# Retimed first-sweep schedule: second graph's lag, layer-1 term and rope/causal/expert setup steps, PE keep-warm counts

A Trainium2 kernel in raw Bass, reviewed for correctness before it was run.

## The reference

~~~python
import numpy as np
import jax
import jax.numpy as jnp
def _softmax(x, axis=-1):
    return jax.nn.softmax(x, axis=axis)
def _gelu(x):
    return jax.nn.gelu(x, approximate=True)
def _silu(x):
    return jax.nn.silu(x)
def _sigmoid(x):
    return jax.nn.sigmoid(x)
def _layernorm(x, axis=-1, eps=1e-05):
    m = jnp.mean(x, axis=axis, keepdims=True)
    v = jnp.var(x, axis=axis, keepdims=True)
    return (x - m) / jnp.sqrt(v + eps)
def _scatter_add(tgt, idx, src, axis=0):
    return tgt.at[idx].add(src)
def _segment_sum(src, seg, n):
    return jax.ops.segment_sum(src, seg, n)
kernel_name = 'mk_xattn_ffn_d1_seqx_r8_9eff33'
def setup_inputs(seed: int=0):
    np.random.seed(seed)
    _w = jnp.asarray
    def _rec_inputs():
        import jax
        import jax.numpy as jnp
        _rk = jax.random.key(seed)
        x = 0.01048 + 0.1018 * jax.random.normal(jax.random.fold_in(_rk, 1), (4, 256, 256), jnp.float32)
        _lenS = 256 - jax.random.randint(jax.random.fold_in(_rk, 7), (4,), 0, max(1, 256 // 4) + 1, jnp.int32)
        _lenS2 = 256 - jax.random.randint(jax.random.fold_in(_rk, 8), (4,), 0, max(1, 256 // 4) + 1, jnp.int32)
        _ctx_512P = jax.random.normal(jax.random.fold_in(_rk, 11), (4, 16, 64), jnp.float32)
        _ctx_512c = jax.random.dirichlet(jax.random.fold_in(_rk, 511), 0.3 * jnp.ones((16,), jnp.float32), (4, 256))
        _ctx_512t = jnp.einsum('bsk,bkd->bsd', _ctx_512c, _ctx_512P)
        _ctx_512t = _ctx_512t * jax.lax.rsqrt(jnp.mean(jnp.square(_ctx_512t)) + 1e-12) * 0.953939
        ctx_512 = -0.000292821 + 1.00034 * (_ctx_512t + 0.3 * jax.random.normal(jax.random.fold_in(_rk, 611), (4, 256, 64), jnp.float32))
        return (x, ctx_512)
    x, ctx_512 = _rec_inputs()
    def _L0_xattn_setup():
        import jax, jax.numpy as jnp
        import numpy as np
        LRELU_ALPHA = 0.2
        MASK_VAL = -10000000000.0
        B, N, F_IN = (4, 256, 64)
        H, F_OUT = (8, 32)
        F_HID = H * F_OUT
        def gat_layer(x, adj, W, a_self, a_neigh, b):
            feat = jnp.einsum('nf,hfo->hno', x, W)
            attn_self = jnp.einsum('hno,ho->hn', feat, a_self)
            attn_neigh = jnp.einsum('hno,ho->hn', feat, a_neigh)
            e = attn_self[:, :, None] + attn_neigh[:, None, :]
            e = jax.nn.leaky_relu(e, LRELU_ALPHA)
            e = e + MASK_VAL * (1.0 - adj)[None, :, :]
            alpha = jax.nn.softmax(e, axis=-1)
            out = jnp.einsum('hnm,hmo->hno', alpha, feat) + b[:, None, :]
            out = jnp.transpose(out, (1, 0, 2)).reshape(out.shape[1], -1)
            return jax.nn.elu(out)
        key = jax.random.key(seed)
        ks = jax.random.split(key, 10)
        feats = jax.random.normal(ks[0], (B, N, F_IN), dtype=jnp.float32)
        a = (jax.random.uniform(ks[1], (B, N, N)) < 0.01).astype(jnp.float32)
        adj = jnp.maximum(a, jnp.eye(N, dtype=jnp.float32)[None])
        s0 = 1.0 / np.sqrt(F_IN)
        s1 = 1.0 / np.sqrt(F_HID)
        return {'feats': feats, 'adj': adj, 'W0': jax.random.normal(ks[2], (H, F_IN, F_OUT), dtype=jnp.float32) * s0, 'a_self0': jax.random.normal(ks[3], (H, F_OUT), dtype=jnp.float32) * 0.1, 'a_neigh0': jax.random.normal(ks[4], (H, F_OUT), dtype=jnp.float32) * 0.1, 'b0': jnp.zeros((H, F_OUT), dtype=jnp.float32), 'W1': jax.random.normal(ks[5], (H, F_HID, F_OUT), dtype=jnp.float32) * s1, 'a_self1': jax.random.normal(ks[6], (H, F_OUT), dtype=jnp.float32) * 0.1, 'a_neigh1': jax.random.normal(ks[7], (H, F_OUT), dtype=jnp.float32) * 0.1, 'b1': jnp.zeros((H, F_OUT), dtype=jnp.float32)}
    _L0_xattn_all = _L0_xattn_setup()
    _L0_xattn_in = {k: v for k, v in _L0_xattn_all.items() if k in ('W0', 'a_self0', 'a_neigh0', 'b0', 'W1', 'a_self1', 'a_neigh1', 'b1')}
    del _L0_xattn_all
    def _L0_ffn_setup():
        import jax, jax.numpy as jnp
        import numpy as np
        ROPE_THETA = 1000000.0
        TOP_K = 2
        def rmsnorm(x, w, eps=1e-06):
            xf = x.astype(jnp.float32)
            n = jax.lax.rsqrt(jnp.mean(xf * xf, axis=-1, keepdims=True) + eps)
            return (xf * n).astype(x.dtype) * w
        def rope_tables(seq_len, head_dim):
            freqs = 1.0 / ROPE_THETA ** (jnp.arange(0, head_dim, 2, dtype=jnp.float32) / head_dim)
            t = jnp.arange(seq_len, dtype=jnp.float32)
            f = jnp.outer(t, freqs)
            return (jnp.cos(f), jnp.sin(f))
        def apply_rope(x, cos, sin):
            half = x.shape[-1] // 2
            x1, x2 = (x[..., :half], x[..., half:])
            c = cos[None, None]
            s = sin[None, None]
            return jnp.concatenate([x1 * c - x2 * s, x2 * c + x1 * s], axis=-1)
        key = jax.random.key(seed)
        ks = jax.random.split(key, 8)
        B, S, D = (2, 256, 256)
        Hq, Hkv, hd = (16, 4, 128)
        E, I = (8, 176)
        sc = 0.02
        return {'hidden': jax.random.normal(ks[0], (B, S, D), jnp.float32), 'attn_norm_w': jnp.ones((D,), jnp.float32), 'q_w': jax.random.normal(ks[1], (Hq * hd, D), jnp.float32) * sc, 'k_w': jax.random.normal(ks[2], (Hkv * hd, D), jnp.float32) * sc, 'v_w': jax.random.normal(ks[3], (Hkv * hd, D), jnp.float32) * sc, 'o_w': jax.random.normal(ks[4], (D, Hq * hd), jnp.float32) * sc, 'q_norm_w': jnp.ones((hd,), jnp.float32), 'k_norm_w': jnp.ones((hd,), jnp.float32), 'ffn_norm_w': jnp.ones((D,), jnp.float32), 'gate_w': jax.random.normal(ks[5], (E, D), jnp.float32) * sc, 'wg': jax.random.normal(ks[6], (E, I, D), jnp.float32) * sc, 'wu': jax.random.normal(ks[7], (E, I, D), jnp.float32) * sc, 'wd': jax.random.normal(jax.random.fold_in(key, 99), (E, D, I), jnp.float32) * sc}
    _L0_ffn_all = _L0_ffn_setup()
    _L0_ffn_in = {k: v for k, v in _L0_ffn_all.items() if k in ('attn_norm_w', 'q_w', 'k_w', 'v_w', 'o_w', 'q_norm_w', 'k_norm_w', 'ffn_norm_w', 'gate_w', 'wg', 'wu', 'wd')}
    del _L0_ffn_all
    return {'x': x, 'ctx_512': ctx_512, 'L0_xattn_W0': _L0_xattn_in['W0'], 'L0_xattn_a_self0': _L0_xattn_in['a_self0'], 'L0_xattn_a_neigh0': _L0_xattn_in['a_neigh0'], 'L0_xattn_b0': _L0_xattn_in['b0'], 'L0_xattn_W1': _L0_xattn_in['W1'], 'L0_xattn_a_self1': _L0_xattn_in['a_self1'], 'L0_xattn_a_neigh1': _L0_xattn_in['a_neigh1'], 'L0_xattn_b1': _L0_xattn_in['b1'], 'L0_ffn_attn_norm_w': _L0_ffn_in['attn_norm_w'], 'L0_ffn_q_w': _L0_ffn_in['q_w'], 'L0_ffn_k_w': _L0_ffn_in['k_w'], 'L0_ffn_v_w': _L0_ffn_in['v_w'], 'L0_ffn_o_w': _L0_ffn_in['o_w'], 'L0_ffn_q_norm_w': _L0_ffn_in['q_norm_w'], 'L0_ffn_k_norm_w': _L0_ffn_in['k_norm_w'], 'L0_ffn_ffn_norm_w': _L0_ffn_in['ffn_norm_w'], 'L0_ffn_gate_w': _L0_ffn_in['gate_w'], 'L0_ffn_wg': _L0_ffn_in['wg'], 'L0_ffn_wu': _L0_ffn_in['wu'], 'L0_ffn_wd': _L0_ffn_in['wd']}
def reference(x, ctx_512, L0_xattn_W0, L0_xattn_a_self0, L0_xattn_a_neigh0, L0_xattn_b0, L0_xattn_W1, L0_xattn_a_self1, L0_xattn_a_neigh1, L0_xattn_b1, L0_ffn_attn_norm_w, L0_ffn_q_w, L0_ffn_k_w, L0_ffn_v_w, L0_ffn_o_w, L0_ffn_q_norm_w, L0_ffn_k_norm_w, L0_ffn_ffn_norm_w, L0_ffn_gate_w, L0_ffn_wg, L0_ffn_wu, L0_ffn_wd):
    import jax
    import jax.numpy as jnp
    def _L0_xattn_ref(feats, adj, W0, a_self0, a_neigh0, b0, W1, a_self1, a_neigh1, b1):
        import jax, jax.numpy as jnp
        import numpy as np
        LRELU_ALPHA = 0.2
        MASK_VAL = -10000000000.0
        B, N, F_IN = (4, 256, 64)
        H, F_OUT = (8, 32)
        F_HID = H * F_OUT
        def gat_layer(x, adj, W, a_self, a_neigh, b):
            feat = jnp.einsum('nf,hfo->hno', x, W)
            attn_self = jnp.einsum('hno,ho->hn', feat, a_self)
            attn_neigh = jnp.einsum('hno,ho->hn', feat, a_neigh)
            e = attn_self[:, :, None] + attn_neigh[:, None, :]
            e = jax.nn.leaky_relu(e, LRELU_ALPHA)
            e = e + MASK_VAL * (1.0 - adj)[None, :, :]
            alpha = jax.nn.softmax(e, axis=-1)
            out = jnp.einsum('hnm,hmo->hno', alpha, feat) + b[:, None, :]
            out = jnp.transpose(out, (1, 0, 2)).reshape(out.shape[1], -1)
            return jax.nn.elu(out)
        def per_graph(x, a):
            h = gat_layer(x, a, W0, a_self0, a_neigh0, b0)
            return gat_layer(h, a, W1, a_self1, a_neigh1, b1)
        return jax.vmap(per_graph)(feats, adj)
    def _L0_ffn_ref(hidden, attn_norm_w, q_w, k_w, v_w, o_w, q_norm_w, k_norm_w, ffn_norm_w, gate_w, wg, wu, wd):
        import jax, jax.numpy as jnp
        import numpy as np
        ROPE_THETA = 1000000.0
        TOP_K = 2
        def rmsnorm(x, w, eps=1e-06):
            xf = x.astype(jnp.float32)
            n = jax.lax.rsqrt(jnp.mean(xf * xf, axis=-1, keepdims=True) + eps)
            return (xf * n).astype(x.dtype) * w
        def rope_tables(seq_len, head_dim):
            freqs = 1.0 / ROPE_THETA ** (jnp.arange(0, head_dim, 2, dtype=jnp.float32) / head_dim)
            t = jnp.arange(seq_len, dtype=jnp.float32)
            f = jnp.outer(t, freqs)
            return (jnp.cos(f), jnp.sin(f))
        def apply_rope(x, cos, sin):
            half = x.shape[-1] // 2
            x1, x2 = (x[..., :half], x[..., half:])
            c = cos[None, None]
            s = sin[None, None]
            return jnp.concatenate([x1 * c - x2 * s, x2 * c + x1 * s], axis=-1)
        B, S, D = hidden.shape
        hd = q_norm_w.shape[0]
        Hq = q_w.shape[0] // hd
        Hkv = k_w.shape[0] // hd
        n_rep = Hq // Hkv
        h = rmsnorm(hidden, attn_norm_w)
        q = (h @ q_w.T).reshape(B, S, Hq, hd)
        k = (h @ k_w.T).reshape(B, S, Hkv, hd)
        v = (h @ v_w.T).reshape(B, S, Hkv, hd)
        q = rmsnorm(q, q_norm_w).transpose(0, 2, 1, 3)
        k = rmsnorm(k, k_norm_w).transpose(0, 2, 1, 3)
        v = v.transpose(0, 2, 1, 3)
        cos, sin = rope_tables(S, hd)
        q = apply_rope(q, cos, sin)
        k = apply_rope(k, cos, sin)
        k = jnp.repeat(k, n_rep, axis=1)
        v = jnp.repeat(v, n_rep, axis=1)
        scale = 1.0 / jnp.sqrt(jnp.float32(hd))
        scores = jnp.einsum('bhqd,bhkd->bhqk', q, k) * scale
        causal = jnp.tril(jnp.ones((S, S), bool))
        scores = jnp.where(causal[None, None], scores, jnp.finfo(scores.dtype).min)
        attn = jnp.einsum('bhqk,bhkd->bhqd', jax.nn.softmax(scores, axis=-1), v)
        attn = attn.transpose(0, 2, 1, 3).reshape(B, S, Hq * hd)
        hidden = hidden + attn @ o_w.T
        h2 = rmsnorm(hidden, ffn_norm_w)
        T = B * S
        E = gate_w.shape[0]
        tok = h2.reshape(T, D)
        probs = jax.nn.softmax(tok @ gate_w.T, axis=-1)
        topv, topi = jax.lax.top_k(probs, TOP_K)
        topw = topv / (jnp.sum(topv, axis=-1, keepdims=True) + 1e-09)
        combine = jnp.zeros((T, E), tok.dtype).at[jnp.arange(T)[:, None], topi].set(topw)
        eg = jnp.einsum('td,eid->eti', tok, wg)
        eu = jnp.einsum('td,eid->eti', tok, wu)
        eo = jnp.einsum('eti,edi->etd', jax.nn.silu(eg) * eu, wd)
        moe_out = jnp.einsum('te,etd->td', combine, eo).reshape(B, S, D)
        return hidden + moe_out
    x = x + _L0_xattn_ref(ctx_512, _layernorm(x, axis=-1), L0_xattn_W0, L0_xattn_a_self0, L0_xattn_a_neigh0, L0_xattn_b0, L0_xattn_W1, L0_xattn_a_self1, L0_xattn_a_neigh1, L0_xattn_b1)
    x = x + _L0_ffn_ref(_layernorm(x, axis=-1), L0_ffn_attn_norm_w, L0_ffn_q_w, L0_ffn_k_w, L0_ffn_v_w, L0_ffn_o_w, L0_ffn_q_norm_w, L0_ffn_k_norm_w, L0_ffn_ffn_norm_w, L0_ffn_gate_w, L0_ffn_wg, L0_ffn_wu, L0_ffn_wd)
    return x
_drawn_inputs = setup_inputs
def setup_inputs(seed=0):
    import zlib
    import numpy as np
    out = dict(_drawn_inputs(seed))
    spreads = {'L0_xattn_b0': (0.0, 0.1),
     'L0_xattn_b1': (0.0, 0.1),
     'L0_ffn_attn_norm_w': (1.0, 0.6),
     'L0_ffn_q_norm_w': (1.0, 0.6),
     'L0_ffn_k_norm_w': (1.0, 0.6),
     'L0_ffn_ffn_norm_w': (1.0, 0.6)}
    factors = {'L0_ffn_gate_w': 8.0, 'L0_ffn_wg': 8.0, 'L0_ffn_wu': 8.0, 'L0_ffn_wd': 8.0}
    for name, (base, spread) in spreads.items():
        noise = np.random.default_rng([zlib.crc32(name.encode()), seed]).standard_normal(out[name].shape)
        drawn = base * np.exp(spread * noise) if base else spread * noise
        out[name] = jnp.asarray(drawn.astype(out[name].dtype))
    for name, factor in factors.items():
        out[name] = (out[name] * factor).astype(out[name].dtype)
    return out
~~~

## The kernel before

This version passed the check below.

Parts that the change does not touch are left out, as marked.

~~~python
import concourse.bass as bass
from concourse import mybir
from contextlib import ExitStack
import math
import numpy as np
F32 = mybir.dt.float32
I32 = mybir.dt.int32
BF16 = mybir.dt.bfloat16
ALU = mybir.AluOpType
ACT = mybir.ActivationFunctionType
AX = mybir.AxisListType
P = 128
B, N, D = 4, 256, 256
T = N // P
KT = D // P
F_IN = 64
H, FO = 8, 32
FE = FO + 1
NP = 3
KZ = NP * 2 * H
HQ, HKV, HD = 16, 4, 128
G = HQ // HKV
E, I = 8, 176
EI = E * I
JT = EI // P
NU = 2 * T * 2
QU = (HQ + HKV) // G * T
LN_EPS, RMS_EPS = 1e-5, 1e-6
SCALE = float(HD) ** -0.5
MASKED = -1e30
MAGIC = 0x5F3759DF
C_ID = 0
C_PICK = C_ID + P
C_ONE = C_PICK + H
C_SELF = C_ONE + H
C_NEIGH = C_SELF + 1
C_TRI = C_NEIGH + 1
C_KEPT = C_TRI + E * E
C_COS = C_KEPT
C_SIN = C_COS + T * HD
C_CAUSAL = C_SIN + T * HD
C_END = C_CAUSAL + P
def constants():
    c = np.zeros((P, C_END), np.float32)
    c[:, C_ID:C_ID + P] = np.eye(P)
    c[:, C_CAUSAL:C_CAUSAL + P] = np.where(np.arange(P)[None, :] > np.arange(P)[:, None], MASKED, 0.0)
    freqs = (np.float32(1.0) / np.float32(1e6) ** (np.arange(0, HD, 2, dtype=np.float32) / np.float32(HD))).astype(np.float32)
    angle = np.outer(np.arange(N, dtype=np.float32), freqs).astype(np.float32)
    cos, sin = np.cos(angle), np.sin(angle)
    for t in range(T):
        rows = slice(t * P, (t + 1) * P)
        c[:, C_COS + t * HD:C_COS + (t + 1) * HD] = np.concatenate([cos[rows], cos[rows]], 1)
        c[:, C_SIN + t * HD:C_SIN + (t + 1) * HD] = np.concatenate([-sin[rows], sin[rows]], 1)
    for p in range(NP):
        for h in range(H):
            self_row, neigh_row = p * 2 * H + h, p * 2 * H + H + h
            c[neigh_row, C_PICK + h] = 1.0
            c[self_row, C_ONE + h] = 1.0
            c[self_row, C_SELF] = 1.0
            c[neigh_row, C_NEIGH] = 1.0
    for e in range(E):
        c[:, C_TRI + e * E:C_TRI + e * E + e] = 1.0
    spread = np.tile(np.repeat(np.eye(E, dtype=np.float32), I, axis=1), (NP, 1))
    return c, spread
N_B, N_P = 64, 36
STEPS = 48
SET, SEQ, XS = (0, 1, 0, 0), (0, 0, 1, 2), 3
BEHIND = 2
TERMS1_AT, ROPE_AT = (15, 16), (39, 40, 41)
WAKE = {2: 3, 7: 4, 8: 14, 19: 3, 20: 3, 21: 3, 22: 3, 23: 3, 24: 3, 25: 3, 26: 3, 27: 3, 28: 3, 30: 4, 31: 14, 43: 20}
WAKE.update({s: 2 for s in tuple(range(9, 19)) + tuple(range(32, 43))})
TERMS_AT = (1, 22)
PARTS_AT = (2, 24)
PAIRS_AT = (3, 26)
UNIT_AT = ((5, 6, 7, 8, 9, 10, 11, 12), (28, 29, 30, 31, 32, 33, 34, 35))
SCORE_LAG, TRANS_LAG, PV_LAG = 1, 4, 5
ELU_LAG = 1
MASK_AT = (2, 3, 4)
OUT_AT = 20
LN2_AT = (44, 44, 46)
HN_AT = 47
QKV_AT = (1, 2, 3, 4, 5, 6, 7, 8, 9, 10, 11, 11)
TURN_AT = (6, 7, 8, 9, 10, 11, 11, 12, 13, 14)
SCORE_AT = (10, 11, 12, 13, 14, 15, 16, 17, 18, 19, 20, 21)
SUM_AT = (12, 13, 14, 15, 15, 16, 17, 18, 19, 20, 21, 22)
PROBT_AT = (14, 15, 16, 17, 18, 19, 20, 21, 21, 22, 23, 24)
AV_AT = (15, 17, 18, 20, 21, 22, 23, 25)
OPROJ_AT = (24, 25, 26, 27, 28, 29, 30, 31)
NORM2_AT = ((27, 29), (31, 32))
H2T_AT = (31, 34)
GATE_AT = (35,)
HALF_AT = (32, 33, 34, 34)
UPDOWN_AT = (36, 37, 38, 38, 39, 40, 40, 41, 42, 43, 44)
MIXING = ((0, 0, 0), (0, 1, 3), (3, 4, 6), (6, 7, 9), (9, 10, 12), (12, 13, 15), (15, 16, 16)) + ((16, 16, 16),) * (JT - 7)
MIXT_AT = (41, 41)
MIX_AT = (42, 42, 43, 43, 44, 45)
DOWN_AT = (44, 45, 46, 47)
O_PARTS = len(OPROJ_AT) // T
KINDS = (("qkv", QKV_AT), ("turn", TURN_AT), ("score", SCORE_AT), ("probT", PROBT_AT), ("av", AV_AT),
         ("oproj", OPROJ_AT[::O_PARTS]), ("h2T", H2T_AT), ("gate", GATE_AT), ("updown", HALF_AT + UPDOWN_AT[len(HALF_AT):]),
         ("mixT", MIXT_AT), ("mix", MIX_AT), ("down", DOWN_AT[:T]))
assert all(SUM_AT[n] > SCORE_AT[n] and PROBT_AT[n] > SUM_AT[n] for n in range(3 * HKV))
assert all(AV_AT[2 * g] > PROBT_AT[3 * g] and AV_AT[2 * g + 1] > PROBT_AT[3 * g + 2] for g in range(HKV))
assert all(MIX_AT[p] >= UPDOWN_AT[min(2 * p + 1, JT - 1)] for p in range(len(MIX_AT)))
assert MIXT_AT[0] > UPDOWN_AT[6]
def work(s):
    return [(kind, n) for kind, steps in KINDS for n, at in enumerate(steps) if at == s]
def use(s):
    w = [x for x in work(s) if x[0] not in ("oproj", "down", "updown")]
    w += [("updown", n) for n, at in enumerate(UPDOWN_AT) if at == s]
    w += [("oproj", n) for n, at in enumerate(OPROJ_AT[O_PARTS - 1::O_PARTS]) if at == s]
    w += [("down", n) for n, at in enumerate(DOWN_AT[-T:]) if at == s]
    return w
def units(l, a):
    return [k for k, at in enumerate(UNIT_AT[l]) if at == a]
def done(l, t):
    return UNIT_AT[l][NU // T * (t + 1) - 1] + PV_LAG
def summed(s):
    return [n for n, at in enumerate(SUM_AT) if at == s]
SLOW = [("score", n) for n in range(3 * HKV)] + [("updown", n) for n in range(JT) if n not in (2, 3)] + [("qkv", n) for n in range(5)]
SLOW_BANKS, QUICK_BANKS = 2, 3
BANKS = SLOW_BANKS + QUICK_BANKS
PLAN = []
for step in range(STEPS):
    PLAN += [("gat", 0, step), ("gat", 1, step - BEHIND), ("prep", 0, step)]
for batch in range(B):
    for step in range(STEPS):
        PLAN += [("gat", batch + 2, step)] if batch + 2 < B else []
        PLAN += [("prep", batch + 1, step)] if batch + 1 < B else []
        PLAN += [("tail", batch, step)]
ORDER = [w for s in range(STEPS) for w in work(s)]
PLACE, FILLS = {}, {}
for first, banks, fills in ((0, SLOW_BANKS, [w for w in ORDER if w in SLOW]),
                            (SLOW_BANKS, QUICK_BANKS, [w for w in ORDER if w not in SLOW])):
    assert len(fills) % banks == 0
    for n, w in enumerate(fills):
        PLACE[w] = (first + n % banks, n // banks)
    for k in range(banks):
        FILLS[first + k] = len(fills) // banks
def block_program(nc, x, ctxT, w0, w1, gat_rows, norm_cols, qk_rows, wqkv, wo, wgate, wgu, wd, consts, spread, out):
    ctx = ExitStack()
    with ctx:
        def sb(name, shape, dt=F32):
            return ctx.enter_context(nc.sbuf_tensor(name, shape, dt))
        def pb(name, shape, dt=F32):
            return ctx.enter_context(nc.psum_tensor(name, shape, dt))
        def sem(name):
            return ctx.enter_context(nc.semaphore(name))
        cst = sb("cst", [P, C_KEPT])
        ident = cst[:, C_ID:C_ID + P]
        identb = sb("identb", [P, P], BF16)
        causal = sb("causal", [P, P], BF16)
        expert_rows = sb("expert_rows", [NP * E, EI], BF16)
        rows = sb("rows", [P, 6 * D])
        w0x = sb("w0x", [F_IN, D + 2 * H])
        w1x = sb("w1x", [P, KT, D + 2 * H])
        cols = sb("cols", [P, 2 * KT])
        rope_c = sb("rope_c", [P, 2, T, HD])
        rope_s = sb("rope_s", [P, 2, T, HD])
        wqkv_sb = sb("wqkv_sb", [P, KT, (HQ + 2 * HKV) * HD])
        wo_sb = sb("wo_sb", [P, HQ, D])
        wgate_sb = sb("wgate_sb", [P, KT, E])
        wgu_sb = sb("wgu_sb", [P, 2, KT, EI])
        wd_sb = sb("wd_sb", [P, JT, D])
        stats = [sb(f"stats{i}", [P, T, 6]) for i in range(2)]
        mv = [sb(f"mv{i}", [P, T, 2]) for i in range(2)]
        rs_v = [sb(f"rs_v{i}", [P, T]) for i in range(2)]
        rs_y = [sb(f"rs_y{i}", [P, T]) for i in range(2)]
        rs_a = [sb(f"rs_a{i}", [P, T]) for i in range(2)]
        gmn = [sb(f"gmn{i}", [P, 3, 2]) for i in range(2)]
        gsum = [sb(f"gsum{i}", [P, H]) for i in range(2)]
        sn_res = [sb(f"sn_res{i}", [P, T, 2 * H]) for i in range(2)]
        parts = [sb(f"parts{i}", [P, T, NP, 2 * H], BF16) for i in range(2)]
        x1 = [sb(f"x1_{i}", [P, T, D]) for i in range(XS)]
        x1_stats = [sb(f"x1_stats{i}", [P, T, 6]) for i in range(XS)]
        ln_mv = sb("ln_mv", [P, T, 2])
        ln_v = sb("ln_v", [P, 2 * T])
        ln_y = sb("ln_y", [P, 2 * T])
        ln_a = sb("ln_a", [P, 2 * T])
        hid = sb("hid", [P, T, D])
        hT = sb("hT", [P, KT, N])
        angles = x1[2][:, :, :].rearrange("p t d -> p (t d)")
        qkw, causal_in = hid[:, 0, :], hid[:, 1, 0:P]
        qT = sb("qT", [P, HQ, N])
        kT = sb("kT", [P, HKV, N])
        v_sb = sb("v_sb", [P, T, HKV * HD])
        prob = sb("prob", [P, 5, 2 * N])
        pT0 = sb("pT0", [P, G, P])
        pT1 = sb("pT1", [P, T, G, P])
        def spare_of(tile, at, size):
            return tile.rearrange("p a n -> p (a n)")[:, at:at + size]
        def lent(tile, at, shape):
            dims = dict(zip("abcd", shape))
            names = " ".join(dims)
            return spare_of(tile, at, math.prod(shape)).rearrange(f"p ({names}) -> p {names}", **dims)
        q_, k_, v_, e_, p1_ = qT[:, :, :], kT[:, :, :], v_sb[:, :, :], prob[:, :, :], pT1[:, :, :, :].rearrange("p m h q -> p (m h) q")
        p0_ = pT0[:, :, :]
        xin = [sb("xin", [P, T, D])[:, :, :], lent(k_, 0, (T, D))]
        cin = [sb("cin", [F_IN, N])[:, :], spare_of(p1_, 0, N)[0:F_IN, :]]
        maskv = [sb("maskv", [P, T, N])[:, :, :], lent(q_, 0, (T, N))]
        feat = [sb("feat", [P, T, H, FE])[:, :, :, :], lent(p1_, N, (T, H, FE))]
        partsT = [sb("partsT", [KZ, N], BF16)[:, :], spare_of(p0_, 0, N // 2)[0:KZ, :].bitcast(BF16)]
        pair_l = [sb("pair_l", [KZ, N], BF16)[:, :], spare_of(p0_, N // 2, N // 2)[0:KZ, :].bitcast(BF16)]
        pair_r = [sb("pair_r", [KZ, H, N], BF16)[:, :, :],
                  spare_of(v_, 0, H * N // 2)[0:KZ, :].bitcast(BF16).rearrange("p (h m) -> p h m", h=H)]
        zs = [sb("zs", [P, 2, 2 * N])[:, :, :], lent(q_, 512, (2, 2 * N))]
        lr = [sb("lr", [P, 2, 2 * N])[:, :, :], lent(q_, 1536, (2, 2 * N))]
        tt = [sb("tt", [P, 3, 2, N])[:, :, :, :], lent(q_, 2560, (3, 2, N))]
        gpT = [sb("gpT", [P, 3, 2, T, P])[:, :, :, :, :],
               lent(e_, 0, (3, 2, T * P)).rearrange("p a h (m i) -> p a h m i", m=T)]
        go = [rows[:, 2 * D:4 * D].rearrange("p (t d) -> p t d", t=T), lent(e_, 1536, (T, D))]
        gex = [sb("gex", [P, T, D])[:, :, :], lent(e_, 2048, (T, D))]
        gT = [sb("gT", [P, KT, N])[:, :, :], lent(k_, 512, (KT, N))]
        early = sb("early", [P, 6, G * HD])[:, :, :]
        raw, sq = early[:, 0:3, :], early[:, 3:6, :]
        m1 = sb("m1", [P, 4, G * HD])
        wprod, rows1 = m1[:, 0, 0:D], early[:, 4, :]
        m2 = sb("m2", [P, 4, G * HD])
        hn = m2[:, 0, :].rearrange("p (t d) -> p t d", t=T)
        ssq = sb("ssq", [P, QU * G])
        rms = sb("rms", [P, QU * G])
        rms_a = sb("rms_a", [P, QU * G])
        h2_v = sb("h2_v", [P, T])
        h2_m = sb("h2_m", [P, T])
        h2_y = sb("h2_y", [P, T])
        h2_a = sb("h2_a", [P, T])
        smx = sb("smx", [P, 3 * HKV, G])
        sneg = sb("sneg", [P, 3 * HKV, G])
        ssum = sb("ssum", [P, 3 * HKV, G])
        srcp = sb("srcp", [P, 3 * HKV, G])
        oT = qT
        late = m1[:, :, :].rearrange("p a (t d) -> p a t d", t=T)
        hid2, osum, h2n = late[:, 0], late[:, 1], late[:, 2]
        ss2 = sb("ss2", [P, T])
        tokT = late[:, 3]
        lg = sb("lg", [P, T, E])
        lmx = sb("lmx", [P, T])
        lex = sb("lex", [P, T, E])
        spare = pT0[:, :, :].rearrange("p h q -> p (h q)")
        cmp1 = spare[:, N:N + T * E * E].rearrange("p (t e j) -> p t e j", t=T, e=E)
        cmp2 = spare[:, N + T * E * E:N + 2 * T * E * E].rearrange("p (t e j) -> p t e j", t=T, e=E)
        rank = sb("rank", [P, T, E])
        mixp = sb("mixp", [P, T, NP, E], BF16)
        mixT = partsT[0][0:NP * E, :]
        th = pT1[:, :, :, :].rearrange("p m h q -> p (m h q)")[:, 0:3 * N].rearrange("p (a n) -> p a n", a=3)
        ga = spare[:, 0:N]
        ah = early.rearrange("p a c -> p (a c)")[:, 0:JT * N].rearrange("p (j n) -> p j n", j=JT)
        yo = rows[:, 0:T * D].rearrange("p (t d) -> p t d", t=T)
        spread_in = ah[0:NP * E, :, :].rearrange("p j n -> p (j n)")[:, 0:EI]
        zb0, tb0, ob0 = pb("zb", [P, 512]), pb("tb", [P, 512]), pb("ob", [P, 512])
        bank = [pb(f"bank{k}", [P, 512]) for k in range(BANKS)]
        zb, tb, ob = [zb0, bank[0]], [tb0, bank[1]], [ob0, bank[2]]
        in_cst, in_w0, in_gat = sem("in_cst"), sem("in_w0"), sem("in_gat")
        in_qkv, in_o, in_gu, in_d = sem("in_qkv"), sem("in_o"), sem("in_gu"), sem("in_d")
        out_free = sem("out_free")
        setup_v, setup_done = sem("setup_v"), sem("setup_done")
        dve_a = sem("dve_a")
        hn_ready, ln_seed, pool_a, ln_ready, hid_ready = sem("hn_ready"), sem("ln_seed"), sem("pool_a"), sem("ln_ready"), sem("hid_ready")
        def two(name):
            return [sem(f"{name}{i}") for i in range(2)]
        in_x, in_c, x_used, c_used = two("in_x"), two("in_c"), two("x_used"), two("c_used")
        z_full, z_free = two("z_full"), two("z_free")
        t_full, t_free = two("t_full"), two("t_free")
        parts_ready, pair_l_ready = two("parts_ready"), two("pair_l_ready")
        pair_r0_ready, pair_r1_ready = two("pair_r0_ready"), two("pair_r1_ready")
        lrelu_done, score_ready, shifted = two("lrelu_done"), two("score_ready"), two("shifted")
        pv_done, o_free = two("pv_done"), two("o_free")
        gout_ready, gexp_ready, gres_ready = two("gout_ready"), two("gexp_ready"), two("gres_ready")
        dve_b = sem("dve_b")
        full = [sem(f"full{k}") for k in range(BANKS)]
        free = [sem(f"free{k}") for k in range(BANKS)]
# ... lines 272 to 345 left out
        def _(pe):
# ... lines 347 to 543 left out
            for what, b, s in PLAN:
# ... lines 545 to 548 left out
                elif what == "prep":
                    prep(b, s)
                    if b == 0:
                        keep_clock(WAKE.get(s, 0))
                else:
                    if b == 0 and s == 0:
# ... lines 555 to 747 left out
        def _(dve):
# ... lines 749 to 1059 left out
            def setup(s):
                if s == UNIT_AT[0][-1]:
                    dve.wait_ge(in_gat, 128)
                if s in TERMS1_AT:
                    apply_terms(1, TERMS1_AT.index(s))
                if s == TERMS1_AT[1]:
                    dve.sem_inc(setup_done, 1)
                if s in ROPE_AT[:2]:
                    rope_tables(ROPE_AT.index(s))
                if s == ROPE_AT[2]:
                    link(dve.tensor_copy(causal[:, :], causal_in))
                    link(dve.tensor_copy(expert_rows[:, :], spread_in))
# ... lines 1072 to 1102 left out
def kernel(**inputs):
# ... lines 1104 to 1130 left out
    args = [nc.dram_tensor(k, v.shape, _mybir.dt.from_np(v.dtype), kind="ExternalInput").ap() for k, v in arrays.items()]
    args.append(nc.dram_tensor("out_dram", (B, N, D), _mybir.dt.float32, kind="ExternalOutput").ap())
# ... lines 1133 to 1136 left out
~~~

## The change

The first sweep runs graph attention for batches 0 and 1 together before any FFN tail starts. The change sets batch 1 six steps behind batch 0 instead of two, so that the heavy steps of the two graphs overlap less. The layer-1 attention terms move one step earlier, and the rope, causal and expert-row setup moves four steps later, into steps where batch 0 has little VectorE work. The dummy matmuls that keep the PE clock up are spread again to fit the new gaps.

~~~diff
--- before.py
+++ after.py
@@ -64,12 +64,12 @@
     return c, spread
 N_B, N_P = 64, 36
 STEPS = 48
 SET, SEQ, XS = (0, 1, 0, 0), (0, 0, 1, 2), 3
-BEHIND = 2
-TERMS1_AT, ROPE_AT = (15, 16), (39, 40, 41)
-WAKE = {2: 3, 7: 4, 8: 14, 19: 3, 20: 3, 21: 3, 22: 3, 23: 3, 24: 3, 25: 3, 26: 3, 27: 3, 28: 3, 30: 4, 31: 14, 43: 20}
-WAKE.update({s: 2 for s in tuple(range(9, 19)) + tuple(range(32, 43))})
+BEHIND = 6
+TERMS1_AT, ROPE_AT = (14, 15), (43, 44, 45)
+WAKE = {2: 3, 4: 2, 6: 3, 7: 3, 8: 14, 25: 3, 26: 3, 27: 3, 28: 4, 29: 4, 30: 10, 47: 10}
+WAKE.update({s: 1 for s in tuple(range(9, 25)) + tuple(range(31, 47))})
 TERMS_AT = (1, 22)
 PARTS_AT = (2, 24)
 PAIRS_AT = (3, 26)
 UNIT_AT = ((5, 6, 7, 8, 9, 10, 11, 12), (28, 29, 30, 31, 32, 33, 34, 35))
~~~

## The check

The check is the build for the chip, then a run in the instruction-level simulator with its race detector on. The run must end, and the outputs must be finite and agree with the reference within bounds. The ways it can end:

A. it passes
B. a data race: two accesses to the same memory (SBUF, PSUM or DRAM) that nothing orders, a PSUM bank conflict among them
C. a semaphore race: a wait that different increments can meet, or an increment or clear that is not ordered with a wait and can change what the wait sees
D. deadlock or hang: instructions wait on each other for ever, whether the build finds the cycle, the simulator stops, or the run times out
E. NaN or inf turns up in an output or on the way
F. wrong values: finite, but they differ from the reference by more than the check allows
G. a read of memory that was never written or still holds another tile's data, or an access out of bounds
H. the build refuses the kernel: no space, an operand or instruction that the hardware rules do not allow, or a check of the builder such as low-precision accumulation
I. the chip stops the program with an error

## The review, before the run

**Batch 1 steps that still run.** `("gat", 1, step - BEHIND)` now covers steps -6 to 41; it covered -2 to 45. Negative steps already occurred and match no `== s` test.
- The last unit is `UNIT_AT[1][-1]` = 35. `done(1, 1)` = 35 + 5 = 40, and `ELU_LAG` puts the closing work at 41.
- So the epilogue just fits, at sweep step 47. Any batch 1 work at step 42 or later, such as late `x1_stats`, would be dropped. The visible constants name none.

**Borrowed buffers of set 1.** `xin[1]`, `gT[1]`, `zs[1]`, `gex[1]` and others lie in `kT`, `qT`, `prob`, `pT0`, `pT1` and `v_sb`. Batch 1 now uses them up to step 47 rather than 43.
- Tail writers come after `gat(1, 41)` in `PLAN` on each engine, and the tail needs several steps before it fills them.
- Across engines, PE has a special case at `b == 0 and s == 0`, and tail evacuations wait on `full[k]`. This looks covered, provided the last reader on each engine signals into that chain.

**PSUM.** Set 1 uses `bank[0]` to `bank[2]`, with PV still active at sweep step 46. Tail PE writes follow in PE order, presumably behind the free counts at tail step 0. The dummy matmuls already ran during active steps of both graphs. Extra ones at 44 to 47 add no engine, only PE writes.

**Layer-1 terms.** The `in_gat` wait is at step 12, and `TERMS1_AT` is 14 and 15. `setup_done` still gets its increment before `TERMS_AT[1]` = 22. `rows1` is `early[:, 4, :]`, columns 2048 to 2559, and `spread_in` ends at 1408, so they are disjoint. Safe.

**Rope inputs.** `angles` is `x1[2]`, first written by batch 2's graph in the next sweep. Reads at 43 and 44 are safe. `spread_in` lies in `early`, first overwritten in the tail. Safe.

**`hid` as staging: least trusted.** `qkw, causal_in = hid[:, 0, :], hid[:, 1, 0:P]`. VectorE reads `qkw` in `rope_tables` at 43 and 44. It reads `causal_in` at 45 through `link(dve.tensor_copy(causal[:, :], causal_in))`.
- Batch 0's LayerNorm result also goes to `hid`, under `LN2_AT = (44, 44, 46)`. Before the change the last staging read was at step 41, three steps before that phase began. Any engine that started from a VectorE signal at 44 was therefore ordered after the reads.
- Now a staging read falls at 45, after the first LN2 steps.
- The semaphores `ln_seed, pool_a, ln_ready, hid_ready` suggest that VectorE seeds the reciprocal roots and GpSimd iterates and reports. `ln_v` holds `2 * T` values, which suggests that `hid` and `hn` each get their own scale from `x1`.
- A separate `hid_ready` then points to a `hid` writer other than VectorE, the natural reader in the residual add.
- If GpSimd writes `hid` after waiting for the step-44 `ln_seed`, that wait says nothing about VectorE's copy at 45. A write to `hid[:, 1, :]` can meet the read of `hid[:, 1, 0:P]`. Step 44's `rope_tables(1)` is exposed too if it follows the seed.
- Being earlier in the step list orders nothing across engines. The Trainium skill's architecture overview says engines run in parallel and synchronize only through semaphores.
- It would be safe if VectorE itself writes `hid` at 46, or if the writer waits on a VectorE event from step 45 or later, such as one of batch 1's at step 46. The shown lines close neither case.

**Deadlock and counts.** The compute engines presumably walk the same `PLAN`, so moving batch 1 keeps producers ahead of consumers. No wait value depends on `BEHIND`, `ROPE_AT` or `WAKE` in the shown code.

**Shapes, dtypes, numerics.** Unchanged. Dummy matmul operands must already be valid at step 2, as before.

Chances: A 37%, B 45%, C 2%, D 6%, E 1%, F 3%, G 4%, H 1%, I 1%.

Forecast: B.

## The result

The version failed with a data race.

~~~text
RaceCondition: Single-core race (core 0)
WRITE(hid) without proper synchronization with prior op READ(hid) which is DVE instruction #301, but this WRITE is only synchronized with DVE instructions through #300.
Prior Instruction I-6494 : DVE TensorCopy out=[dt.bfloat16@causal_set:[[128, 128], [1, 128]]] in=[dt.float32@hid_set+256:[[512, 128], [1, 128]]]  update:S[setup_v]++1
Current Instruction I-4958 :  PL TensorScalarPtr out=[dt.float32@hid_set+256:[[512, 128], [1, 256]]] in=[dt.float32@x1_0_set+256:[[512, 128], [1, 256]], dt.float32@ln_mv_set+2:[[4, 128], [1, 1]], dt.float32@ln_y_set+1:[[4, 128], [1, 1]]] op0=AluOpType.subtract reverse0=False op1=AluOpType.mult reverse1=False apply_transpose=False is_tensor_scalar_addr=False is_scalar_tensor_tensor=False is_tensor_tensor_scan=False negate_second_output=False  update:S[hid_ready]++1
~~~

## The repair

A later version passed the same check. Against the failing version:

~~~diff
--- before.py
+++ after.py
@@ -60,19 +60,19 @@
             c[neigh_row, C_NEIGH] = 1.0
     for e in range(E):
         c[:, C_TRI + e * E:C_TRI + e * E + e] = 1.0
     spread = np.tile(np.repeat(np.eye(E, dtype=np.float32), I, axis=1), (NP, 1))
     return c, spread
 N_B, N_P = 64, 36
 STEPS = 48
 SET, SEQ, XS = (0, 1, 0, 0), (0, 0, 1, 2), 3
 BEHIND = 6
-TERMS1_AT, ROPE_AT = (14, 15), (43, 44, 45)
+TERMS1_AT, ROPE_AT = (14, 15), (25, 26, 27)
 WAKE = {2: 3, 4: 2, 6: 3, 7: 3, 8: 14, 25: 3, 26: 3, 27: 3, 28: 4, 29: 4, 30: 10, 47: 10}
 WAKE.update({s: 1 for s in tuple(range(9, 25)) + tuple(range(31, 47))})
 TERMS_AT = (1, 22)
 PARTS_AT = (2, 24)
 PAIRS_AT = (3, 26)
 UNIT_AT = ((5, 6, 7, 8, 9, 10, 11, 12), (28, 29, 30, 31, 32, 33, 34, 35))
 SCORE_LAG, TRANS_LAG, PV_LAG = 1, 4, 5
 ELU_LAG = 1
 MASK_AT = (2, 3, 4)
~~~

## Why

**The fault.** Three things set it up: `ROPE_AT` became `(43, 44, 45)`, `LN2_AT = (44, 44, 46)` stayed, and `hid` carries two kinds of data.

`qkw, causal_in = hid[:, 0, :], hid[:, 1, 0:P]` uses `hid` as staging for setup data. The last setup step, `ROPE_AT[2]`, empties the second half through `link(dve.tensor_copy(causal[:, :], causal_in))`. After the change that copy stands at step 45 of VectorE's program. The phase that refills `hid` with batch 0's normalized rows begins at step 44.

**How the message comes about.**
- The prior instruction is the VectorE `TensorCopy` into `causal_set`. It reads 128 columns from `hid_set+256`. With `D` = 256, offset 256 is the start of `hid[:, 1, :]`, so the read covers elements 256 to 383. It is VectorE instruction #301 and increments `setup_v`, as the `link` call suggests.
- The current instruction runs on GpSimd (`PL`). It subtracts and multiplies by `ln_mv` and `ln_y` scalars, reads `x1_0_set+256`, writes 256 columns from `hid_set+256`, and increments `hid_ready`. It covers elements 256 to 511, so all 128 columns of the read lie inside the write.
- What GpSimd has waited for reaches VectorE only through #300. The copy is the very next VectorE instruction, so nothing orders the read before the write.

In the version before the change, which passed, `ROPE_AT` was `(39, 40, 41)`. All three staging steps stood before step 44 in VectorE's program. The GpSimd lines are not printed, but a wait on a VectorE event from step 44 or later would then also have covered the staging reads. That order was never stated as a wait of its own. It came from where the steps stood, and moving the last one to 45 put it behind the event GpSimd waits for.

**The repair.** One line changes: `ROPE_AT` goes from `(43, 44, 45)` to `(25, 26, 27)`. The causal copy now stands at step 27, well before step 44, so a wait that reaches the LN2 phase on VectorE includes it. The same wait that was too short now covers the read. This is a cure and not a silenced check: the read is ordered before the write by an existing wait, and the later version passed the same check.

The new steps also fit the other staging buffers on the printed lines. `angles` lies in `x1[2]`; if `x1` is indexed by batch modulo `XS`, which the printed lines do not show, its first writer is batch 2's graph work, which starts only in the next sweep. `spread_in` ends at column 1408 of `early` (8 × 176). `rows1`, the fifth 512-column block, starts at 2048.

**What is not a fault in itself.** The repaired version keeps `BEHIND = 6`, `TERMS1_AT` = `(14, 15)` and both new `WAKE` lines, and it passes. The second graph's lag, the earlier layer-1 terms and the dummy matmuls are therefore not faults in themselves.

**What is not settled.**
- Which VectorE instruction is #300, and which semaphore GpSimd waits on. `ln_seed` is a guess from its name.
- How `rope_tables(1)` at step 44 reads `qkw`, which is `hid[:, 0, :]`: the body of `rope_tables` is not printed, but whatever VectorE read there stands before #301 in its program and is covered through #300. The message names only the second half.
- Whether `(39, 40, 41)` would pass together with `BEHIND = 6`. It also stands before step 44, but no run of it is shown.

## On a chip

It can do harm on a chip: the Trainium skill's architecture overview says that engines run in parallel, synchronize only through semaphores, and that unsynchronized access to the same memory is a real hazard. If GpSimd's write lands before VectorE's copy, `causal` takes normalized rows in place of the mask, and the attention scores that use it come out wrong. Whether GpSimd would in fact arrive first is not shown by any run.

## The review in hindsight

The review was right, and it named the buffer, both engines and the half of `hid` that the tool reported. The deciding step was to ask what shares memory with the moved reads, and then to set step 45 against `LN2_AT = (44, 44, 46)`: "If GpSimd writes `hid` after waiting for the step-44 `ln_seed`, that wait says nothing about VectorE's copy at 45."

It inferred the GpSimd writer from semaphore names such as `pool_a` and `hid_ready`, and said that the printed lines did not close the case. The tool confirms the writer: a `PL` instruction that reads `ln_y` and updates `hid_ready`. That the wait is on `ln_seed` is still not shown.

Its side remark that `rope_tables(1)` at step 44 "is exposed too if it follows the seed" is not borne out: that call stands before the copy, #301, in VectorE's program, and GpSimd was synchronized with VectorE through #300.

## What to carry to other kernels

When a step in a hand-made schedule is moved later, list every buffer that the step reads and find the next writer of the same bytes, views and staging aliases included. If that writer sits on another engine, find the event it waits for and check that the moved read still stands before that event in its own engine's program, and that the event is signalled by an engine instruction on completion, or behind a wait or an explicit drain that covers the read, since an increment on a sequencer-only instruction does not by itself show that earlier engine work has finished. A lower step number orders nothing between engines. One-time setup data staged in a working buffer should be consumed before the phase that refills the buffer begins, and a refilling engine other than the reader must wait on an event that shows the last read complete.
